# GpSimd instruction order around the third layer norm's inverse deviation and the FFN bias add, from step 1 into the steady steps

A Trainium2 kernel in raw Bass, reviewed for correctness before it was run.

## The reference

~~~python
import numpy as np
import jax
import jax.numpy as jnp
def _softmax(x, axis=-1):
    return jax.nn.softmax(x, axis=axis)
def _gelu(x):
    return jax.nn.gelu(x, approximate=True)
def _silu(x):
    return jax.nn.silu(x)
def _sigmoid(x):
    return jax.nn.sigmoid(x)
def _layernorm(x, axis=-1, eps=1e-05):
    m = jnp.mean(x, axis=axis, keepdims=True)
    v = jnp.var(x, axis=axis, keepdims=True)
    return (x - m) / jnp.sqrt(v + eps)
def _scatter_add(tgt, idx, src, axis=0):
    return tgt.at[idx].add(src)
def _segment_sum(src, seg, n):
    return jax.ops.segment_sum(src, seg, n)
kernel_name = 'mk_perceiver_d1_seqx_r4_9c2898'
def setup_inputs(seed: int=0):
    np.random.seed(seed)
    _w = jnp.asarray
    def _rec_inputs():
        import jax
        import jax.numpy as jnp
        _rk = jax.random.key(seed)
        x = -0.000125 + 0.9999 * jax.random.normal(jax.random.fold_in(_rk, 1), (16, 64, 1024), jnp.float32)
        _lenS = 64 - jax.random.randint(jax.random.fold_in(_rk, 7), (16,), 0, max(1, 64 // 4) + 1, jnp.int32)
        _lenS2 = 1024 - jax.random.randint(jax.random.fold_in(_rk, 8), (16,), 0, max(1, 1024 // 4) + 1, jnp.int32)
        _ctx_4096P = jax.random.normal(jax.random.fold_in(_rk, 11), (16, 16, 1024), jnp.float32)
        _ctx_4096c = jax.random.dirichlet(jax.random.fold_in(_rk, 511), 0.3 * jnp.ones((16,), jnp.float32), (16, 1024))
        _ctx_4096t = jnp.einsum('bsk,bkd->bsd', _ctx_4096c, _ctx_4096P)
        _ctx_4096t = _ctx_4096t * jax.lax.rsqrt(jnp.mean(jnp.square(_ctx_4096t)) + 1e-12) * 0.953939
        ctx_4096 = -5.72187e-05 + 0.999849 * (_ctx_4096t + 0.3 * jax.random.normal(jax.random.fold_in(_rk, 611), (16, 1024, 1024), jnp.float32))
        return (x, ctx_4096)
    x, ctx_4096 = _rec_inputs()
    def _L0_xattn_setup():
        import jax, jax.numpy as jnp
        import numpy as np
        QMIN = 0.0
        QMAX = 255.0
        def fake_quant(x, scale, zp):
            s = scale.reshape(())
            z = zp.reshape(())
            q = jnp.clip(jnp.round(x / s + z), QMIN, QMAX)
            return (q - z) * s
        key = jax.random.key(seed)
        k1, k2 = jax.random.split(key)
        B, M, K, N = (4, 512, 1024, 1024)
        x1 = jax.random.normal(k1, (B, M, K), dtype=jnp.float32)
        x2 = jax.random.normal(k2, (B, K, N), dtype=jnp.float32)
        x1_scale = jnp.full((1,), 8.0 / 255.0, dtype=jnp.float32)
        x1_zp = jnp.full((1,), 128.0, dtype=jnp.float32)
        x2_scale = jnp.full((1,), 8.0 / 255.0, dtype=jnp.float32)
        x2_zp = jnp.full((1,), 128.0, dtype=jnp.float32)
        return {'x1': x1, 'x2': x2, 'x1_scale': x1_scale, 'x1_zp': x1_zp, 'x2_scale': x2_scale, 'x2_zp': x2_zp}
    _L0_xattn_all = _L0_xattn_setup()
    _L0_xattn_in = {k: v for k, v in _L0_xattn_all.items() if k in ('x1_scale', 'x1_zp', 'x2_scale', 'x2_zp')}
    del _L0_xattn_all
    def _L0_attn_setup():
        import math
        import jax, jax.numpy as jnp
        import numpy as np
        NUM_HEADS = 32
        HIDDEN = 1024
        HEAD_DIM = HIDDEN // NUM_HEADS
        NEG_INF = -1e+30
        def _alibi_slopes(n: int) -> jnp.ndarray:
            cp2 = 2 ** math.floor(math.log2(n))
            base = 2.0 ** (-2.0 ** (-(math.log2(cp2) - 3)))
            slopes = base ** np.arange(1, cp2 + 1, dtype=np.float64)
            if cp2 != n:
                extra_base = 2.0 ** (-2.0 ** (-(math.log2(2 * cp2) - 3)))
                rem = min(cp2, n - cp2)
                extra = extra_base ** np.arange(1, 1 + 2 * rem, 2, dtype=np.float64)
                slopes = np.concatenate([slopes, extra])
            return jnp.asarray(slopes, dtype=jnp.float32)
        key = jax.random.key(seed)
        k1, k2, k3 = jax.random.split(key, 3)
        B, S = (2, 512)
        hidden_states = jax.random.normal(k1, (B, S, HIDDEN), dtype=jnp.float32)
        Wqkv = jax.random.normal(k2, (HIDDEN, NUM_HEADS * HEAD_DIM + 2 * HEAD_DIM), dtype=jnp.float32) * 0.02
        Wo = jax.random.normal(k3, (HIDDEN, HIDDEN), dtype=jnp.float32) * 0.02
        return {'hidden_states': hidden_states, 'Wqkv': Wqkv, 'Wo': Wo}
    _L0_attn_all = _L0_attn_setup()
    _L0_attn_in = {k: v for k, v in _L0_attn_all.items() if k in ('Wqkv', 'Wo')}
    del _L0_attn_all
    def _L0_ffn_setup():
        import jax, jax.numpy as jnp
        import numpy as np
        @jax.custom_vjp
        def ste_sign(w):
            return jnp.sign(w)
        def _ste_fwd(w):
            return (jnp.sign(w), w)
        def _ste_bwd(w, g):
            mask = ((w > -1) & (w < 1)).astype(g.dtype)
            return (g * mask,)
        ste_sign.defvjp(_ste_fwd, _ste_bwd)
        key = jax.random.key(seed)
        k = jax.random.split(key, 6)
        B, S, H, O, E = (4, 512, 1024, 1024, 8)
        return {'x': jax.random.normal(k[0], (B, S, H), dtype=jnp.float32), 'weight': jax.random.normal(k[1], (O, H), dtype=jnp.float32) * 0.02, 'bias': jax.random.normal(k[2], (O,), dtype=jnp.float32) * 0.02, 'gate_w': jax.random.normal(k[3], (E, H), dtype=jnp.float32) * 0.02, 'in_channel_scale': jax.random.normal(k[4], (E, H), dtype=jnp.float32), 'out_channel_scale': jax.random.normal(k[5], (E, O), dtype=jnp.float32)}
    _L0_ffn_all = _L0_ffn_setup()
    _L0_ffn_in = {k: v for k, v in _L0_ffn_all.items() if k in ('weight', 'bias', 'gate_w', 'in_channel_scale', 'out_channel_scale')}
    del _L0_ffn_all
    return {'x': x, 'ctx_4096': ctx_4096, 'L0_xattn_x1_scale': _L0_xattn_in['x1_scale'], 'L0_xattn_x1_zp': _L0_xattn_in['x1_zp'], 'L0_xattn_x2_scale': _L0_xattn_in['x2_scale'], 'L0_xattn_x2_zp': _L0_xattn_in['x2_zp'], 'L0_attn_Wqkv': _L0_attn_in['Wqkv'], 'L0_attn_Wo': _L0_attn_in['Wo'], 'L0_ffn_weight': _L0_ffn_in['weight'], 'L0_ffn_bias': _L0_ffn_in['bias'], 'L0_ffn_gate_w': _L0_ffn_in['gate_w'], 'L0_ffn_in_channel_scale': _L0_ffn_in['in_channel_scale'], 'L0_ffn_out_channel_scale': _L0_ffn_in['out_channel_scale']}
def reference(x, ctx_4096, L0_xattn_x1_scale, L0_xattn_x1_zp, L0_xattn_x2_scale, L0_xattn_x2_zp, L0_attn_Wqkv, L0_attn_Wo, L0_ffn_weight, L0_ffn_bias, L0_ffn_gate_w, L0_ffn_in_channel_scale, L0_ffn_out_channel_scale):
    import jax
    import jax.numpy as jnp
    def _L0_xattn_ref(x1, x2, x1_scale, x1_zp, x2_scale, x2_zp):
        import jax, jax.numpy as jnp
        import numpy as np
        QMIN = 0.0
        QMAX = 255.0
        def fake_quant(x, scale, zp):
            s = scale.reshape(())
            z = zp.reshape(())
            q = jnp.clip(jnp.round(x / s + z), QMIN, QMAX)
            return (q - z) * s
        q1 = fake_quant(x1, x1_scale, x1_zp)
        q2 = fake_quant(x2, x2_scale, x2_zp)
        return jnp.matmul(q1, q2)
    def _L0_attn_ref(hidden_states, Wqkv, Wo):
        import math
        import jax, jax.numpy as jnp
        import numpy as np
        NUM_HEADS = 32
        HIDDEN = 1024
        HEAD_DIM = HIDDEN // NUM_HEADS
        NEG_INF = -1e+30
        def _alibi_slopes(n: int) -> jnp.ndarray:
            cp2 = 2 ** math.floor(math.log2(n))
            base = 2.0 ** (-2.0 ** (-(math.log2(cp2) - 3)))
            slopes = base ** np.arange(1, cp2 + 1, dtype=np.float64)
            if cp2 != n:
                extra_base = 2.0 ** (-2.0 ** (-(math.log2(2 * cp2) - 3)))
                rem = min(cp2, n - cp2)
                extra = extra_base ** np.arange(1, 1 + 2 * rem, 2, dtype=np.float64)
                slopes = np.concatenate([slopes, extra])
            return jnp.asarray(slopes, dtype=jnp.float32)
        B, S, H = hidden_states.shape
        nH, d = (NUM_HEADS, HEAD_DIM)
        scale = d ** (-0.5)
        qkv = hidden_states @ Wqkv
        q = qkv[..., :nH * d].reshape(B, S, nH, d)
        k = qkv[..., nH * d:nH * d + d]
        v = qkv[..., nH * d + d:]
        scores = jnp.einsum('bqhd,bkd->bhqk', q, k) * scale
        pos_q = jnp.arange(S)[:, None]
        pos_k = jnp.arange(S)[None, :]
        slopes = _alibi_slopes(nH)
        alibi = slopes[:, None, None] * (pos_k - pos_q).astype(jnp.float32)
        causal = pos_k <= pos_q
        scores = jnp.where(causal[None, None], scores + alibi[None], NEG_INF)
        probs = jax.nn.softmax(scores, axis=-1)
        attn = jnp.einsum('bhqk,bkd->bqhd', probs, v).reshape(B, S, H)
        return attn @ Wo
    def _L0_ffn_ref(x, weight, bias, gate_w, in_channel_scale, out_channel_scale):
        import jax, jax.numpy as jnp
        import numpy as np
        @jax.custom_vjp
        def ste_sign(w):
            return jnp.sign(w)
        def _ste_fwd(w):
            return (jnp.sign(w), w)
        def _ste_bwd(w, g):
            mask = ((w > -1) & (w < 1)).astype(g.dtype)
            return (g * mask,)
        ste_sign.defvjp(_ste_fwd, _ste_bwd)
        B, S, H = x.shape
        xf = x.reshape(-1, H)
        router_logits = xf @ gate_w.T
        routing = jax.nn.softmax(router_logits.astype(jnp.float32), axis=1).astype(x.dtype)
        in_scale = routing @ in_channel_scale
        out_scale = routing @ out_channel_scale
        wb = ste_sign(weight)
        out = xf * in_scale @ wb.T * out_scale + bias
        return out.reshape(B, S, -1)
    x = x + _L0_xattn_ref(_layernorm(x, axis=-1), ctx_4096, L0_xattn_x1_scale, L0_xattn_x1_zp, L0_xattn_x2_scale, L0_xattn_x2_zp)
    x = x + _L0_attn_ref(_layernorm(x, axis=-1), L0_attn_Wqkv, L0_attn_Wo)
    x = x + _L0_ffn_ref(_layernorm(x, axis=-1), L0_ffn_weight, L0_ffn_bias, L0_ffn_gate_w, L0_ffn_in_channel_scale, L0_ffn_out_channel_scale)
    return x
_drawn_inputs = setup_inputs
def setup_inputs(seed=0):
    import zlib
    import numpy as np
    out = dict(_drawn_inputs(seed))
    spreads = {}
    factors = {'L0_attn_Wqkv': 8.0, 'L0_attn_Wo': 8.0, 'L0_ffn_bias': 64.0}
    for name, (base, spread) in spreads.items():
        noise = np.random.default_rng([zlib.crc32(name.encode()), seed]).standard_normal(out[name].shape)
        drawn = base * np.exp(spread * noise) if base else spread * noise
        out[name] = jnp.asarray(drawn.astype(out[name].dtype))
    for name, factor in factors.items():
        out[name] = (out[name] * factor).astype(out[name].dtype)
    return out
~~~

## The kernel before

This version failed with a data race:

~~~text
RaceCondition: Single-core race (core 0)
READ(small) without proper synchronization with prior op WRITE(small) which is Pool instruction #56, but this READ is only synchronized with Pool instructions through #54.
Prior Instruction I-342 :  PL TensorTensor wait:S[s_pool]>=20 out=[dt.float32@small_set+11:[[21, 128], [1, 1]]] in=[dt.float32@small_set+10:[[21, 128], [1, 1]], dt.float32@consts_set:[[2, 128], [1, 1]]] op=AluOpType.pow  update:S[s_rstd2]++1
Current Instruction I-1701 : DVE TensorScalarPtr wait:S[s_rstd2]>=2 out=[dt.float32@XL_set:[[1024, 128], [1, 1024]]] in=[dt.float32@X1_set:[[1024, 128], [1, 1024]], dt.float32@small_set+4:[[21, 128], [1, 1]], dt.float32@small_set+11:[[21, 128], [1, 1]]] op0=AluOpType.subtract reverse0=False op1=AluOpType.mult reverse1=False apply_transpose=False is_tensor_scalar_addr=False is_scalar_tensor_tensor=False is_tensor_tensor_scan=False negate_second_output=False  update:S[s_xl2]++1
~~~

Parts that the change does not touch are left out, as marked.

~~~python
from contextlib import ExitStack
import numpy as np
import concourse.bass as bass
from concourse import mybir
F32 = mybir.dt.float32
F16 = mybir.dt.float16
BF16 = mybir.dt.bfloat16
U8 = mybir.dt.uint8
FP8 = mybir.dt.float8e4
I16 = mybir.dt.int16
I32 = mybir.dt.int32
ALU = mybir.AluOpType
ACT = mybir.ActivationFunctionType
AX = mybir.AxisListType
P = 128
B, S, H = 16, 64, 1024
TILES = B * S // P
NH, D = 32, 32
NQKV = NH * D + 2 * D
KT = H // P
E = 8
HALF = 512
EPS = 1e-5
NEG_INF = -1e30
SCALE = float(D) ** -0.5
C_W, C_LN, C_ATT, C_XS = 256.0, 1024.0, 16.0, 16.0
ITEMS = 8
RING = 4
BRING = 6
XBUFS = 4
BASE = 1024.0
BASE_PAIR = float(np.array([0x64006400], np.uint32).view(np.float32)[0])
# ... lines 33 to 40 left out
class Step:
    def __init__(self, i):
        self.i = i
        self.next = i + 1 < TILES
    def is_step(self, *steps):
        return self.i in steps
    def use(self, name):
# ... lines 48 to 52 left out
def turns():
# ... lines 54 to 58 left out
    for i in range(2, TILES + 1):
        if i > 2:
            uses += of(i - 1, "PT00 PT01 O0 PT10 PT11 O1")
        uses += of(i, "T10 T11 Tk") if i < TILES else []
        uses += of(i - 1, "T20 T21 rl rT is0 is1")
    return {use: n for n, use in enumerate(uses)}
TURNS = turns()
# ... lines 66 to 84 left out
def build(nc, x, context, wqkv, wo, w_t, bias, quant_in, small_in, scales_in, alibi, out):
    ctx = ExitStack()
    with ctx:
        def sb(name, shape, dt):
            return ctx.enter_context(nc.sbuf_tensor(name, shape, dt))
        def sem(name):
            return ctx.enter_context(nc.semaphore(name))
# ... lines 92 to 120 left out
        X = [sb(f"X{k}", [P, H], F32) for k in range(XBUFS)]
        XL = sb("XL", [P, H], F32)
# ... lines 123 to 126 left out
        XS = [sb(f"XS_{p}", [P, KT, P], F16) for p in ("hi", "lo")]
# ... lines 128 to 134 left out
        PT = [sb(f"PT_{p}", [P, 2, HALF], F16) for p in ("hi", "lo")]
# ... lines 136 to 146 left out
        C = ctx.enter_context(nc.psum_tensor("C", [P, 2, HALF], F32))
        T = ctx.enter_context(nc.psum_tensor("T", [P, 2, HALF], F32))
        R = ctx.enter_context(nc.psum_tensor("R", [P, 4, HALF], F32))
# ... lines 150 to 206 left out
        s_rT = sem("s_rT")
        s_is = sem("s_is")
        s_xs = sem("s_xs")
        s_xshi = sem("s_xshi")
        s_os = sem("s_os")
        s_ose = sem("s_ose")
        s_ffn = sem("s_ffn")
        s_fe = sem("s_fe")
        s_y = sem("s_y")
        s_xslo = sem("s_xslo")
        s_end = sem("s_end")
        s_free = [sem(f"s_free{k}") for k in range(2)]
        s_dve = sem("s_dve")
        s_step = sem("s_step")
        s_pool = sem("s_pool")
        x_v = x.rearrange("b s h -> (b s) h").rearrange("(t p) h -> t p h", p=P)
        out_v = out.rearrange("b s h -> (b s) h").rearrange("(t p) h -> t p h", p=P)
        ctx_v = context.rearrange("b (k p) n -> b p k n", p=P)
        wqkv_v = wqkv.rearrange("(k p) n -> p k n", p=P)
        wo_v = wo.rearrange("(k p) n -> p k n", p=P)
        wt_v = w_t.rearrange("(k p) n -> p k n", p=P)
        def uses(t, c):
            return t * 2 + c // RING + (2 if t > 1 else 0)
        def weight_uses(kind):
            return uses(1, ITEMS - 1) + {"wo": 1, "ffn": 2}[kind]
        def weight_piece(k):
            return ring[:, k, :].rearrange("p (k n) -> p k n", k=2)
        def piece(t, h, b):
            return t * 4 + 2 * h + b
        def heads(h, b):
            return Pr[:, b, h * HALF:(h + 1) * HALF]
        def by_head(h, b):
            return heads(h, b).rearrange("p (g k) -> p g k", k=S)
        def of_heads(h, b):
            return mx[:, b, 8 * h:8 * h + 8]
        def to_heads(h, b):
            return of_heads(h, b).unsqueeze(2).broadcast_to([P, 8, S])
        def scores_to(t, h):
            return R[:, 2:4, :] if t < 2 and h == 1 else R[:, 0:2, :]
        def subtract_max(e, t, h, b):
            e.wait_ge(s_mx, piece(t, h, b) + 1)
            e.tensor_tensor(by_head(h, b), by_head(h, b), to_heads(h, b), ALU.subtract)\
                .then_inc(s_sub[b], 1)
        def attT_half(part, h):
            return attT[part][:, 4 * h:4 * h + 4, :].rearrange("p g (b t) -> p b g t", b=2)
        scales_raw = [X[2 + k][0:4 * E, :] for k in range(2)]
        def project_to(m, n):
            return C[:, 1 - n, :] if m == 0 else R[:, n, :]
        def query_to(i, n):
            return C[:, 1 - n, :] if i == 1 else R[:, 2 + n, :]
        def ffn_to(t, n):
            return C[:, n, :] if t == TILES - 2 else R[:, 2 + n, :]
        last_sums = (R[:, 2, :], C[:, 0, 0:HALF // 2], C[:, 1, 0:HALF // 2])
        last_cols = (slice(0, HALF), slice(HALF, 3 * HALF // 2), slice(3 * HALF // 2, H))
        last_rows = (slice(0, 2), slice(2, 4), slice(4, KT))
        def last_scales(c):
            return R[:, 3, :] if c == 2 else T[:, Step(TILES).bank(f"is{c}"), 0:HALF // 2]
        block = ctx.enter_context(nc.Block())
        @block.sync
        def _(e):
            def load_piece(slot, use, dst, src):
                at_least(e, s_rf[slot], use)
                e.dma_start(dst, src).then_inc(s_ld[slot], 16)
            def load_context(t, first, count):
                for c in range(first, first + count):
                    pair, b = divmod(c, 2)
                    src = ctx_v[t * 2 + b:t * 2 + b + 1, :, 2 * pair:2 * pair + 2, :]
                    load_piece(c % RING, uses(t, c),
                               ring[:, c % RING, :].rearrange("p (k n) -> p k n", k=2),
                               src.rearrange("o p k n -> (o p) k n"))
            def turn_over(t):
                e.wait_ge(s_a, t + 1)
                at_least(e, s_ctx, t * 4)
                e.dma_start_transpose(out=aT[:, :, :], in_=a16[:, :]).then_inc(s_aT, 16)
            e.dma_start(quant[:, :], quant_in).then_inc(s_quant, 16)
            def loads(t):
                load_context(t, 0, 4)
                if t == 0:
                    e.dma_start(X[1][:, :], x_v[1]).then_inc(s_x[1], 16)
                if t == 1:
                    e.dma_start(alibi_sb[:, :], alibi).then_inc(s_alibi, 16)
                if t in (2, 3):
                    turn_over(t)
                load_context(t, 4, 2)
                if t == 0:
                    for k in range(2):
                        e.dma_start(scales_raw[k], scales_in[:, k, :]).then_inc(s_scales, 16)
                    e.dma_start(small_sb[:, :], small_in).then_inc(s_const, 16)
                load_context(t, 6, 2)
                if t > 3:
                    turn_over(t)
            loads(0)
            for k in range(KT):
                e.dma_start(wqkv_raw[k], wqkv_v[:, k, :]).then_inc(s_lw[k], 16)
            loads(1)
            for k in range(KT // 2):
                load_piece(k, weight_uses("wo"), weight_piece(k), wo_v[:, 2 * k:2 * k + 2, :])
            for k in range(KT // 2):
                load_piece(k, weight_uses("ffn"), weight_piece(k), wt_v[:, 2 * k:2 * k + 2, :])
            e.dma_start(bias_sb[:, :], bias.rearrange("(o n) -> o n", o=1).broadcast_to([P, H]))\
                .then_inc(s_bias, 16)
            for t in range(2, TILES):
                loads(t)
            def store(t, cols):
                e.dma_start(out_v[t, :, cols], X[t % XBUFS][:, cols]).then_inc(s_out, 16)
            e.wait_ge(s_y, (TILES - 1) * 2)
            store(TILES - 2, slice(0, H))
            for n in range(2):
                e.wait_ge(s_y, (TILES - 1) * 2 + n + 1)
                store(TILES - 1, last_cols[n])
            e.wait_ge(s_end, 1)
            store(TILES - 1, last_cols[2])
            e.wait_ge(s_out, 16 * (TILES + 2))
        dq = 1.0 / (C_W * C_LN)
        @block.gpsimd
        def _(e):
            chain = Chain(e, s_pool)
            link = chain.link
            e.memset(rs[:, 3:4], 0.0).then_inc(s_warm, 1)
            e.memset(bfill[:, BRING * H // 2:], BASE_PAIR).then_inc(s_fill, 1)
            for m in (ident, ident_h):
                link(e.memset(m[:, :], 0.0))
                link(e.affine_select(out=m[:, :], in_=m[:, :], compare_op=ALU.not_equal,
                                     fill=1.0, base=0, pattern=[[-1, P]], channel_multiplier=1))
            for hi, lo in vbd:
                link(e.memset(hi[:, :, :], 0.0))
                link(e.memset(lo[:, :, :], 0.0))
            for k, value in enumerate((-0.5, EPS)):
                link(e.memset(consts[:, k:k + 1], value))
            e.nop().then_inc(s_init, 1)
            def inv_std(k, t):
                e.wait_ge(s_st[k], t + 1)
                link(e.tensor_tensor(rstd[k][:, 0:1], mv[k][:, 1:2], consts[:, 1:2], ALU.add))
                e.tensor_tensor(rstd[k][:, 1:2], rstd[k][:, 0:1], consts[:, 0:1], ALU.pow)\
                    .then_inc(s_rstd[k], 1)
            def with_row_sum(t):
                e.wait_ge(s_row, t + 1)
                x_t = X[t % XBUFS]
                e.tensor_tensor(x_t[:, :], x_t[:, :], rowsum[:, 1:2].broadcast_to([P, H]), ALU.add)\
                    .then_inc(s_xc, 1)
            def with_bias(m):
                if m == 0:
                    e.wait_ge(s_bias, 16)
                e.wait_ge(s_xl2, m + 1 + (m == TILES - 1))
                x_m = X[m % XBUFS]
                e.tensor_tensor(x_m[:, :], x_m[:, :], bias_sb[:, :], ALU.add).then_inc(s_x2b, 1)
            def total(t, n):
                cols, x_t = slice(n * HALF, (n + 1) * HALF), X[t % XBUFS]
                e.wait_ge(s_fe, t * 2 + n + 1)
                if n == 0:
                    e.wait_ge(s_x2b, t + 1)
                e.tensor_tensor(x_t[:, cols], x_t[:, cols], XL[:, cols], ALU.add).then_inc(s_y, 1)
            def normalize(t, h, b):
                e.wait_ge(s_rcp, piece(t, h, b) + 1)
                e.tensor_tensor(by_head(h, b), by_head(h, b), to_heads(h, b), ALU.mult).then_inc(s_nrm, 1)
            def entry():
                inv_std(0, 0)
                with_row_sum(0)
                inv_std(0, 1)
                with_row_sum(1)
            def step_0(s):
                inv_std(1, 0)
                subtract_max(e, 0, 0, 1)
            def step_1(s, ahead):
                normalize(0, 0, 0)
                normalize(0, 0, 1)
                subtract_max(e, 0, 1, 1)
                normalize(0, 1, 0)
                normalize(0, 1, 1)
                inv_std(1, 1)
                inv_std(0, 2)
                subtract_max(e, 1, 0, 1)
                normalize(1, 0, 0)
                normalize(1, 0, 1)
                subtract_max(e, 1, 1, 1)
                normalize(1, 1, 0)
                normalize(1, 1, 1)
                inv_std(0, 3)
                inv_std(2, 0)
                with_row_sum(2)
                with_bias(0)
                with_row_sum(3)
                inv_std(2, 1)
                inv_std(1, 2)
                total(0, 0)
                total(0, 1)
            def opening(s):
                m = s.i - 1
                subtract_max(e, m, 1, 1)
                normalize(m, 1, 0)
                normalize(m, 1, 1)
                with_bias(m)
                total(s.i - 2, 0)
                inv_std(1, s.i)
                if s.next:
                    inv_std(0, s.i + 1)
                total(s.i - 2, 1)
                if s.next:
                    with_row_sum(s.i + 1)
            def burst(s):
                inv_std(2, s.i - 1)
                subtract_max(e, s.i, 0, 1)
                normalize(s.i, 0, 0)
                normalize(s.i, 0, 1)
            def tail(s, last):
                t = TILES - 1
                subtract_max(e, t, 1, 1)
                normalize(t, 1, 0)
                normalize(t, 1, 1)
                with_bias(t - 1)
                total(t - 1, 0)
                inv_std(2, t)
                with_bias(t)
                total(t - 1, 1)
                x_t = X[t % XBUFS]
                for n in range(2):
                    cols = last_cols[n]
                    e.wait_ge(s_fe, t * 2 + n + 1)
                    e.tensor_tensor(x_t[:, cols], x_t[:, cols], XL[:, cols], ALU.add).then_inc(s_y, 1)
            run_steps(entry, step_0, step_1, opening, burst, tail)
        @block.scalar
        def _(e):
            def hi_part(dst, src, scale, done):
                e.activation(dst, src, ACT.Identity, scale=scale).then_inc(done, 1)
            def load_x(t):
                if t < XBUFS:
                    e.wait_ge(s_prep, 3)
                else:
                    e.wait_ge(s_out, 16 * (t - XBUFS + 1))
                e.dma_start(X[t % XBUFS][:, :], x_v[t]).then_inc(s_x[t % 2], 16)
            def conv(t, c):
                slot, use = c % RING, uses(t, c)
                e.wait_ge(s_ld[slot], (use + 1) * 16)
                before = (t - 1) * 4 + 4 if c < 2 else (t - 1) * 4 + c // 2 + 1
                at_least(e, s_ctx, before if c < BRING else t * 4 + 1)
                e.activation(b8[:, c % BRING, :], ring[:, slot, :], ACT.Identity, scale=qR2,
                             bias=qZ2).then_inc(s_rf[slot], 1)
            def wqkv_hi(first, count):
                for k in range(first, first + count):
                    e.wait_ge(s_lw[k], 16)
                    e.activation(Wqkv[0][:, k, :], wqkv_raw[k], ACT.Identity, scale=C_W).then_inc(s_whi, 1)
            def wo_hi(k):
                e.wait_ge(s_ld[k], (weight_uses("wo") + 1) * 16)
                if k == 0:
                    e.wait_ge(s_wlo, KT)
                e.activation(Wo[0][:, 2 * k:2 * k + 2, :], weight_piece(k), ACT.Identity, scale=C_W)\
                    .then_inc(s_whi, 1)
            def sign(k):
                e.wait_ge(s_ld[k], (weight_uses("ffn") + 1) * 16)
                e.activation(sgn[:, 2 * k:2 * k + 2, :], weight_piece(k), ACT.Sign, scale=1.0,
                             saturate=False).then_inc(s_rf[k], 1)
            def exp(t, h, b):
                e.wait_ge(s_sub[b], t * 2 + h + 1)
                e.activation(heads(h, b), heads(h, b), ACT.Exp).then_inc(s_exp, 1)
            def outscale_copy(s):
                t = s.i - 2
                e.wait_ge(s_os, t + 1)
                e.wait_ge(s_T2, t * 2 + 2)
                if t == TILES - 1:
                    e.wait_ge(s_y, t * 2)
                e.activation(XL[:, :], R[:, 0:2, :].rearrange("p a n -> p (a n)"), ACT.Identity)\
                    .then_inc(s_ose, 1)
            def store(s):
                t = s.i - 2
                e.wait_ge(s_y, t * 2 + 2)
                e.dma_start(out_v[t:t + 1].rearrange("o p h -> (o p) h"), X[t % XBUFS][:, :])\
                    .then_inc(s_out, 16)
            def pt_hi(s, h, b):
                n = piece(s.i - 1, h, b)
                e.wait_ge(s_PT, n + 1)
                at_least(e, s_pv, n - 1)
                hi_part(PT[0][:, b, :], T[:, s.bank(f"PT{h}{b}"), :], 1.0, s_pthi)
            def o_hi(s, h):
                m = s.i - 1
                e.wait_ge(s_pv, m * 4 + 2 * h + 2)
                at_least(e, s_wo, m * 2)
                e.activation(attT_half(0, h), T[:, s.bank(f"O{h}"), :]
                             .rearrange("p (b g t) -> p b g t", b=2, t=S),
                             ACT.Identity, scale=C_ATT).then_inc(s_ohi, 1)
            def t1_hi(s, c):
                e.wait_ge(s_T1, s.i * 2 + c + 1)
                if c == 0:
                    at_least(e, s_qT, s.i * 2)
                hi_part(T16[0][:, 4 * c:4 * c + 4, :].rearrange("p k t -> p (k t)"),
                        T[:, s.bank(f"T1{c}"), :], C_LN, s_t1hi)
            def k_copy(s):
                e.wait_ge(s_kv, s.i + 1)
                at_least(e, s_Tk, s.i)
                e.activation(k_sb[:, :].rearrange("p (r d) -> p r d", r=4),
                             C[:, 0, 0:D].unsqueeze(1).broadcast_to([P, 4, D]), ACT.Identity,
                             scale=dq).then_inc(s_k, 1)
            def v_copy(s):
                e.wait_ge(s_kv, s.i + 1)
                at_least(e, s_pv, (s.i - 1) * 4)
                hi, _ = vbd[s.i % 2]
                for b in range(2):
                    for h in range(2):
                        last = e.activation(hi[h * S:(h + 1) * S, b, h * D:(h + 1) * D],
                                            C[b * S:(b + 1) * S, 0, D:2 * D], ACT.Identity, scale=dq)
                last.then_inc(s_vhi, 1)
            def t2_copy(s, c):
                m = s.i - 1
                e.wait_ge(s_T2, m * 2 + c + 1)
                hi_part(ln2T[:, 4 * c:4 * c + 4, :].rearrange("p k t -> p (k t)"),
                        T[:, s.bank(f"T2{c}"), :], 1.0, s_free[s.bank(f"T2{c}")])
            def q_hi(s, c):
                e.wait_ge(s_qT, s.i * 2 + c + 1)
                at_least(e, s_sc, s.i * 2)
                hi_part(qT[0][:, :, 4 * c:4 * c + 4, :].rearrange("p b g t -> p b (g t)"),
                        query_to(s.i, c).rearrange("p (b q) -> p b q", b=2), dq, s_qhi)
            def k_hi(s):
                e.wait_ge(s_Tk, s.i + 1)
                if s.is_step(0):
                    e.wait_ge(s_const, 16)
                at_least(e, s_sc, s.i * 2)
                for j in range(2):
                    last = e.activation(kbd[0][:, :, j * S:(j + 1) * S],
                                        T[:, s.bank("Tk"), 0:P].rearrange("p (b k) -> p b k", b=2),
                                        ACT.Identity, scale=pair_sb[:, j:j + 1])
                last.then_inc(s_khi, 1)
            def t0_copy(s):
                bank = s.bank("T0")
                e.wait_ge(s_T0, s.i + 2)
                at_least(e, s_ctx, s.i * 4 + 4)
                e.activation(aT[:, :, :].rearrange("p k t -> p (k t)"), T[:, bank, :].bitcast(F16),
                             ACT.Identity).then_inc(s_free[bank], 1)
            def router_exp(s):
                m = s.i - 1
                e.wait_ge(s_nmx, m + 1)
                e.activation(rt[:, E:2 * E], rt[:, 0:E], ACT.Exp, bias=rs[:, 0:1]).then_inc(s_rexp, 1)
            def rt_copy(s):
                m = s.i - 1
                e.wait_ge(s_rT, m + 1)
                at_least(e, s_os, m)
                hi_part(rT[:, :], T[0:4 * E, s.bank("rT"), :].bitcast(F16)[:, 0:P], 1.0,
                        s_free[s.bank("rT")])
            def xs_hi(s, c):
                m = s.i - 1
                e.wait_ge(s_xs, m * 2 + c + 1)
                if c == 0:
                    at_least(e, s_ffn, m * 2)
                hi_part(XS[0][:, 4 * c:4 * c + 4, :], ln2T[:, 4 * c:4 * c + 4, :], 1.0, s_xshi)
            e.dma_start(X[0][:, :], x_v[0]).then_inc(s_x[0], 16)
            e.wait_ge(s_warm, 1)
            e.wait_ge(s_fill, 2)
            e.activation(rs[:, 2:3], rs[:, 3:4], ACT.Identity)
            e.wait_ge(s_prep, 1)
            def entry():
                conv(0, 0)
                conv(0, 1)
                conv(0, 2)
                t0_copy(Step(-1))
                conv(0, 3)
                conv(0, 4)
                conv(0, 5)
            def step_0(s):
                conv(0, 6)
                conv(0, 7)
                wqkv_hi(0, 2)
                t0_copy(s)
                wqkv_hi(2, 2)
                t1_hi(s, 0)
                t1_hi(s, 1)
                wqkv_hi(4, 4)
                for c in range(4):
                    conv(1, c)
                k_copy(s)
                q_hi(s, 0)
                k_hi(s)
                q_hi(s, 1)
                v_copy(s)
                conv(1, 4)
                exp(0, 0, 0)
                conv(1, 5)
                exp(0, 0, 1)
            def step_1(s, ahead):
                conv(1, 6)
                exp(0, 1, 0)
                exp(0, 1, 1)
                pt_hi(s, 0, 0)
                pt_hi(s, 0, 1)
                conv(1, 7)
                o_hi(s, 0)
                load_x(2)
                load_x(3)
                pt_hi(s, 1, 0)
                pt_hi(s, 1, 1)
                wo_hi(0)
                t1_hi(s, 0)
                t1_hi(s, 1)
                o_hi(s, 1)
                wo_hi(1)
                k_copy(s)
                v_copy(s)
                wo_hi(2)
                wo_hi(3)
                k_hi(s)
                sign(0)
                q_hi(s, 0)
                sign(1)
                sign(2)
# ... lines 608 to 707 left out
        def _(e):
            chain = Chain(e, s_dve)
            link = chain.link
            def lo_part(dst, src, hi, scale, done):
                if scale == 1.0:
                    e.tensor_tensor(dst, src, hi, ALU.subtract).then_inc(done, 1)
                else:
                    e.scalar_tensor_tensor(dst, src, scale, hi, ALU.mult, ALU.subtract)\
                        .then_inc(done, 1)
# ... lines 717 to 766 left out
            def norm0_rows(t):
                at_least(e, s_T1, 2 * max(t - 1, 2) if t > 1 else 0)
                e.wait_ge(s_rstd[0], t + 1)
                link(e.tensor_scalar(tok[:, :], x_in(t)[:, :], mv[0][:, 0:1], rstd[0][:, 1:2],
# ... lines 771 to 857 left out
            def x2(s, n):
# ... lines 859 to 865 left out
                if n == 0:
                    half_stats(2, x_m, 0)
                else:
                    stats(2, x_m, (1,))
            def last_norm2(m):
# ... lines 871 to 1091 left out
        def _(e):
# ... lines 1093 to 1116 left out
            def context(t, pair):
                if pair == 0:
                    if t < 2:
                        emptied(Step(t - 1), "T0")
                    else:
                        e.wait_ge(s_aT, 16 * (t - 1))
                    if t == 2:
# ... lines 1124 to 1152 left out
            def kv(s, ks=range(KT)):
# ... lines 1154 to 1157 left out
                for k in ks:
                    if s.is_step(0):
                        e.wait_ge(s_wlo, k + 1)
                    last = split_product(C[:, 0, 0:2 * D], [t[:, k, :] for t in T16],
# ... lines 1162 to 1164 left out
            def query(s, n, ks=range(KT)):
                if k_low(ks):
                    if s.is_step(1):
                        e.wait_ge(s_k, 2)
                        e.wait_ge(s_v, 2)
# ... lines 1170 to 1220 left out
            def project(s, n, ks):
                m = s.i - 1
                if k_low(ks):
# ... lines 1224 to 1226 left out
                    elif m == 1:
                        e.wait_ge(s_stt, piece(1, 0, 1) + 1)
                    else:
                        e.wait_ge(s_ose, m)
                else:
                    emptied(s, "O1")
                for k in ks:
# ... lines 1234 to 1240 left out
            def t2(s):
                m = s.i - 1
                rows = tok if m == TILES - 1 else XL
                e.wait_ge(s_xl2, m + 1)
                for c in range(2):
# ... lines 1246 to 1264 left out
            def inscale(s, c):
                bank = bank_for(s, f"is{c}")
                if c == 0:
                    emptied(s, "rT")
                    if s.is_step(1):
                        e.wait_ge(s_prep, 3)
                for k in range(4):
# ... lines 1272 to 1275 left out
            def outscale(s, n):
                if s.i <= TILES:
                    emptied(Step(s.i - 1), f"is{n}")
                if s.is_step(2):
                    e.wait_ge(s_x2, 3 + n)
                elif s.i <= TILES:
# ... lines 1282 to 1288 left out
            def ffn(s, n, ks):
                if s.is_step(2) and n == 0 and k_low(ks):
                    e.wait_ge(s_stt, piece(1, 1, 1) + 1)
                if n == 0 and s.i <= TILES:
                    emptied(Step(s.i - 1), "is0" if k_low(ks) else "is1")
                if s.i == TILES and n == 0:
                    e.wait_ge(s_v, TILES)
# ... lines 1296 to 1464 left out
_INS = ["x", "ctx_4096", "L0_attn_Wqkv", "L0_attn_Wo", "L0_ffn_weight", "L0_ffn_bias"]
_SCALARS = ["L0_xattn_x1_scale", "L0_xattn_x1_zp", "L0_xattn_x2_scale", "L0_xattn_x2_zp"]
# ... lines 1467 to 1476 left out
def kernel(**inputs):
# ... lines 1478 to 1482 left out
    arrays["quant_in"] = np.tile(quant[None, :], (P, 1))
    arrays["small_in"] = small_table(np.asarray(inputs["L0_ffn_gate_w"]))
    scales = [np.asarray(inputs[n]) for n in ("L0_ffn_in_channel_scale", "L0_ffn_out_channel_scale")]
    arrays["scales_in"] = np.tile(np.stack(scales, axis=1), (4, 1, 1))
# ... lines 1487 to 1489 left out
    args = [nc.dram_tensor(n, a.shape, mybir.dt.from_np(a.dtype), kind="ExternalInput").ap()
            for n, a in arrays.items()]
    out = nc.dram_tensor("out", (B, S, H), F32, kind="ExternalOutput").ap()
# ... lines 1493 to 1496 left out
~~~

## The change

The GpSimd queue computes each tile's inverse standard deviation (`inv_std`), adds the FFN bias to the residual (`with_bias`) and adds the FFN result (`total`). Step 1 already computes `inv_std(2, 1)`, so the steady-state `burst` should not write that statistic again while VectorE reads it. In step 2 the burst therefore skips `inv_std` and uses the place for `with_bias(1)`, which neither step 1 nor the later openings issue. From step 3 on, `burst` computes `inv_std(2, s.i - 1)` as before.

~~~diff
--- before.py
+++ after.py
@@ -403,9 +403,12 @@
                 total(s.i - 2, 1)
                 if s.next:
                     with_row_sum(s.i + 1)
             def burst(s):
-                inv_std(2, s.i - 1)
+                if s.is_step(2):
+                    with_bias(1)
+                else:
+                    inv_std(2, s.i - 1)
                 subtract_max(e, s.i, 0, 1)
                 normalize(s.i, 0, 0)
                 normalize(s.i, 0, 1)
             def tail(s, last):
~~~

## The check

The check is the build for the chip, then a run in the instruction-level simulator with its race detector on. The run must end, and the outputs must be finite and agree with the reference within bounds. The ways it can end:

A. it passes
B. a data race: two accesses to the same memory (SBUF, PSUM or DRAM) that nothing orders, a PSUM bank conflict among them
C. a semaphore race: a wait that different increments can meet, or an increment or clear that is not ordered with a wait and can change what the wait sees
D. deadlock or hang: instructions wait on each other for ever, whether the build finds the cycle, the simulator stops, or the run times out
E. NaN or inf turns up in an output or on the way
F. wrong values: finite, but they differ from the reference by more than the check allows
G. a read of memory that was never written or still holds another tile's data, or an access out of bounds
H. the build refuses the kernel: no space, an operand or instruction that the hardware rules do not allow, or a check of the builder such as low-precision accumulation
I. the chip stops the program with an error

## The review, before the run

**The reported race.** Counting `link` calls on the Pool queue gives 10 in the setup. Then come (0,0) 11, (0,1) 12, (1,0) 13, (1,1) 14, (0,2) 15, (0,3) 16, (2,0) 17, (2,1) 18 and (1,2) 19. Number 20 is `inv_std(2, 1)` a second time, in `burst(2)`. That is the `S[s_pool]>=20` of the message, so the duplicate was the racing write. The change removes it, and each `inv_std(2, t)` is now issued once: 0 and 1 in `step_1`, 2 to 6 in `burst(3..7)`, 7 in `tail`.

**The new `with_bias(1)` in `burst(2)`.** It waits `s_xl2 >= 2`, so it follows VectorE's read of X1 in the third norm of tile 1. That norm waits `s_rstd2 >= 2`, which `step_1` supplies. It also orders `inv_std(2, 2)` after the read of the old `rstd[2]`. The X1 buffer is not reloaded until its store is done. This looks safe.

**Order of the steps.** The score pieces fix it. `burst(2)` handles `subtract_max(e, s.i, 0, 1)` for tile 2, and `opening(3)` handles `subtract_max(e, m, 1, 1)` with m = 2. `step_1` already covers all of tile 1. So the Pool runs `step_1`, `burst(2)`, `opening(3)`, `burst(3)`, and so on to `tail`.

**`opening(3)`, the place that deserves the least trust.** Here m = 2, and `with_bias(m)` waits on `e.wait_ge(s_xl2, m + 1 + (m == TILES - 1))`, that is `s_xl2 >= 3`. The message shows one full-width VectorE instruction raising `s_xl2` for tile 1, and the wait counts one per tile before the last. Count 3 therefore means the third norm of tile 2 has run.
- By the pattern of the message (tile 1 waits `s_rstd2>=2`), that norm waits `s_rstd2 >= 3`. After the change the Pool has issued only `inv_std(2, 0)` and `inv_std(2, 1)`, so the count is 2.
- The third increment is `inv_std(2, 2)`, in `burst(3)`, behind `with_bias(2)` in the same in-order queue.
- Pool waits for VectorE and VectorE waits for a later Pool instruction. Before the change, the stray duplicate would have supplied the third count.

**A second cycle at the same place.** The norm writes `XL`, which `total` reads as the previous tile's FFN result. The message says VectorE's norm of tile 1 was synchronized through Pool #54. With the duplicate add and pow as #55 and #56, #54 is `total(0, 1)`. So the norm of tile 2 should need `total(1, 1)`, and in `opening(3)` both halves of `total(1, ·)` also stand after `with_bias(2)`. Supplying the missing `inv_std` alone would not free the queue.

**Index evidence.** `tail` plays the same part for tile 7 and issues `with_bias(t - 1)` before `total(t - 1, 0)`, then `inv_std(2, t)`, then `with_bias(t)`. The matching line in `opening` would be `with_bias(s.i - 2)`. As written, the bias adds are 0, 1, 2 to 6, then 6 again and 7: nine increments of `s_x2b` for eight tiles. If the queue did get through, tile 6 would receive the bias twice.

**Checked and found safe.** `normalize(2, 1, ·)` stands before the blocked wait, so Pool's part of tile 2's attention can finish. `total(0, ·)` has `s_x2b >= 1` from `with_bias(0)`. `inv_std(1, ·)`, `inv_std(0, ·)` and `with_row_sum` are each issued once per tile. No shape, dtype or allocation changes, so the build should take it as before.

**What remains uncertain.** The VectorE body of the third norm is not shown. A race in step 2 that the earlier stop hid could be reported first.

Chances: A 2%, B 4%, C 1%, D 90%, E 0.5%, F 1.5%, G 0.5%, H 0.3%, I 0.2%.

Forecast: D.

## The result

The version deadlocked.

~~~text
DeadlockException: Deadlock detected!
simulate(): machine quiescent with 7 timeline(s) still parked — deadlock:
  core 0 I-164: parked on SemWait { wait: SyncWait { sync_type: semaphore, id: 112, ant_name: Some("s_rf3"), wait_mode: sem_ge_imm, wait_value: Some(11), wait_reg: None }, receive_overhead_ns: 0 }
  core 0 I-1799: parked on SemWait { wait: SyncWait { sync_type: semaphore, id: 134, ant_name: Some("s_rstd0"), wait_mode: sem_ge_imm, wait_value: Some(5), wait_reg: None }, receive_overhead_ns: 7 }
  core 0 I-1802: parked on DeviceAcquire { device: Engine { engine: DVE, component: WAIT_STAGE }, role: OTHER, parts: DeviceParts { mask: 65535, mode: 0 } }
  core 0 I-354: parked on SemWait { wait: SyncWait { sync_type: semaphore, id: 169, ant_name: Some("s_xl2"), wait_mode: sem_ge_imm, wait_value: Some(3), wait_reg: None }, receive_overhead_ns: 35 }
  core 0 I-356: parked on DeviceAcquire { device: Engine { engine: Pool, component: WAIT_STAGE }, role: OTHER, parts: DeviceParts { mask: 65535, mode: 0 } }
  core 0 I-4502: parked on SemWait { wait: SyncWait { sync_type: semaphore, id: 187, ant_name: Some("s_free0"), wait_mode: sem_ge_imm, wait_value: Some(20), wait_reg: None }, receive_overhead_ns: 12 }
  core 0 I-851: parked on SemWait { wait: SyncWait { sync_type: semaphore, id: 163, ant_name: Some("s_pv"), wait_mode: sem_ge_imm, wait_value: Some(12), wait_reg: None }, receive_overhead_ns: 4 }
  Core 0: DVE waits for PL, PL waits for DVE.
  The program has branches, so an instruction said to be still to come may never run.
  Core 0: DVE is stuck at I-1799 (TensorScalarPtr, kernel.py:773): s_rstd0 (Sem134) is 4 and must be >= 5. PL I-365 (TensorTensor, kernel.py:340) would add 1, but comes 6 instructions after I-354, where PL is stuck; 3 more instructions would add to it.
  Core 0: PL is stuck at I-354 (TensorTensor, kernel.py:352): s_xl2 (Sem169) is 2 and must be >= 3. DVE I-1847 (TensorScalarPtr, kernel.py:767) would add 1, but comes 30 instructions after I-1799, where DVE is stuck; 6 more instructions would add to it.
  Core 0: PE is stuck at I-4502 (EventSemaphore, just before kernel.py:1220): s_free0 (Sem187) is 19 and must be >= 20. DVE I-1806 (TensorTensor, kernel.py:716) would add 1, but comes 4 instructions after I-1799, where DVE is stuck; 40 more instructions would add to it.
  Core 0: SP is stuck at I-164 (DMACopy, kernel.py:269): s_rf3 (Sem112) is 10 and must be >= 11. ACT I-860 (Activation, kernel.py:445) would add 1, but comes 6 instructions after I-851, where ACT is stuck; 7 more instructions would add to it.
[cut]
~~~

## The repair

A later version passed the same check. Against the failing version:

~~~diff
--- before.py
+++ after.py
@@ -389,30 +389,28 @@
                 inv_std(2, 1)
                 inv_std(1, 2)
                 total(0, 0)
                 total(0, 1)
             def opening(s):
                 m = s.i - 1
                 subtract_max(e, m, 1, 1)
                 normalize(m, 1, 0)
                 normalize(m, 1, 1)
-                with_bias(m)
+                with_bias(s.i - 2)
                 total(s.i - 2, 0)
                 inv_std(1, s.i)
                 if s.next:
                     inv_std(0, s.i + 1)
                 total(s.i - 2, 1)
                 if s.next:
                     with_row_sum(s.i + 1)
             def burst(s):
-                if s.is_step(2):
-                    with_bias(1)
-                else:
+                if not s.is_step(2):
                     inv_std(2, s.i - 1)
                 subtract_max(e, s.i, 0, 1)
                 normalize(s.i, 0, 0)
                 normalize(s.i, 0, 1)
             def tail(s, last):
                 t = TILES - 1
                 subtract_max(e, t, 1, 1)
                 normalize(t, 1, 0)
                 normalize(t, 1, 1)
~~~

## Which parts matter

Each of these was run through the same check:

- only the part of the repair at lines 398 to 398 (from `with_bias(m)`) of the failing version: failed with a data race ("RaceCondition: Single-core race (core 0) / READ(X1) without proper synchronization with prior op WRITE(X1) which is Pool instruction #62, but this READ is only synchronized with Pool instructions through #59. / Prior Instruction I-354 :  PL TensorTensor wait:S[s_xl2]>=2 out=[dt.float32@X1_set:[[1024, 128], [1, 1024]]] in=[dt.float32@X1_set:[[1024, 128], [1, 1024]], dt.float32@bias_sb_set:[[1024, 128], [1, 1024]]] op=AluOpType.add  update:S[s_x2b]++1")
- only the part of the repair at lines 407 to 409 (from `if s.is_step(2):`) of the failing version: deadlocked, as before

## Why

**The lines.** The waiting line is `with_bias(m)` in `opening`, where `m = s.i - 1`. Inside it stands `e.wait_ge(s_xl2, m + 1 + (m == TILES - 1))`. The tool's Pool wait is `s_xl2 (Sem169) is 2 and must be >= 3`, which gives m = 2 and so `opening(3)`.

**Code order on the two engines.** In `opening(3)` the Pool order is `with_bias(2)`, `total(1, 0)`, `inv_std(1, 3)`, `inv_std(0, 4)`. The tool agrees: I-365 (kernel.py:340) comes 6 instructions after I-354. On VectorE, I-1799 (kernel.py:773) stands first and I-1847, the next increment of `s_xl2`, comes 30 instructions later. The change adds three lines above, so line 773 is the `tensor_scalar` of `norm0_rows`, with its wait `e.wait_ge(s_rstd[0], t + 1)`. A wait for 5 means t = 4, the first norm of tile 4.

**The cycle.**
- `inv_std(0, t)` has run for t = 0 to 3, so `s_rstd0` is 4. The fifth increment is `inv_std(0, 4)`, which is I-365, behind the Pool's stuck I-354.
- `s_xl2` is 2. The third increment is I-1847, behind VectorE's stuck I-1799.
- Pool at I-354 therefore waits for VectorE, and VectorE at I-1799 waits for Pool.

TensorE waits for `s_free0` from I-1806, which is also behind I-1799. SP waits for ScalarE's I-860, behind I-851. ScalarE's wait on `s_pv` has no holder printed.

**The change.** It did not write the faulty line; `with_bias(m)` was already there, and the race stopped the earlier version first. Whether that version would then have hung here is not run. The openings that matter have m = 2 to 6, so tile 1 had no bias and tile 6 had two (`opening(7)` and `tail`). The change added `with_bias(1)` to `burst(2)` and left the index one tile too far ahead.

**The repair.** `with_bias(s.i - 2)` makes `opening(3)` wait for `s_xl2 >= 2`, a value the report shows already reached. The Pool can then go on to `inv_std(0, 4)`. The biases become 0 in `step_1`, 1 to 5 in the openings, and 6 and 7 in `tail`, once each. This cures the order and the count.

The `burst` part alone still deadlocks, so the index line is what removes the cycle. The index line alone gives a data race, so both parts are needed. With it alone, tile 1 gets its bias in `burst(2)` and again in `opening(3)`. From `total(0, 1)` as #54, the Pool order is `with_bias(1)` #55, three score instructions #56 to #58, three more #59 to #61, and the second `with_bias(1)` #62, as the tool says. `total(1, 0)` waits for `s_fe >= 3` and for `s_x2b >= 2`; #55 and `with_bias(0)` already satisfy the second, so that wait does not order it after #62. The reader is not printed; `total(1, 0)` fits but is an inference. A doubled bias would also give wrong values, not run.

Skipping `inv_std` in step 2 is kept by `if not s.is_step(2):`. That skip answers the original race and is no edge of the printed cycle.

**Not settled.** No run shows whether the wait for `s_rstd2 >= 3` would have closed a further cycle behind this one.

## On a chip

Yes, the kernel would hang on a chip as well, though no chip run is shown. The waits and increments are in the program itself, and the Trainium skill's page "TensorE: Matmul & The Clock Gate" states that VectorE's and GpSimd's queues are strict FIFO, so neither engine can reach the instruction that the other needs.

## The review in hindsight

The forecast and the Pool side were right. The deciding step was to put m = 2 into the wait of `with_bias(m)` and ask which VectorE instruction raises `s_xl2` a third time. The comparison with `tail`, which led to `with_bias(s.i - 2)`, named the later repair, and the count of nine increments for eight tiles showed that there was one call too many.

The closing edge was a different one. The review had VectorE waiting at "`s_rstd2 >= 3`"; it stopped earlier, at `s_rstd0 >= 5`. The flaw is in the safe list: "`inv_std(1, ·)`, `inv_std(0, ·)` and `with_row_sum` are each issued once per tile." That checks the count and not the position. `inv_std(0, s.i + 1)` stands after `with_bias(m)` in the printed `opening`, and `norm0_rows` prints its wait on `s_rstd[0]`. That VectorE runs the first norm of tile 4 before the third norm of tile 2 lies in lines left out, so the exact edge could not be proved beforehand; it could have been listed as a suspect.

## What to carry to other kernels

When work moves between software-pipelined steps, tabulate for each helper, together with any code that does its work in its place, the tile index per trip: every tile (with each half or piece, where the helper takes one) should appear exactly once, over prologue, steady steps and tail. Then, for each wait in an in-order queue, list what that queue issues later and whether the engine being waited for needs any of it first, directly or through another engine; the right count of increments does not help if one stands behind the wait. An extra call that fills a gap also raises its semaphore early, so a later wait by count may be met by the wrong call.
